# A change to a kernel

A Trainium2 kernel in raw Bass. Each change is traced through the code before it is run; then its result is given, and at the end why.

## The inputs

From the reference program:

~~~python
kernel_name = 'mk_xattn_ffn_d1_seqx_r4_129f37'
~~~

The reference program's inputs, by name, type and shape:

~~~text
x: float32 [4, 512, 512]
ctx_1024: float32 [4, 512, 256]
L0_xattn_Wq: float32 [128, 256]
L0_xattn_bq: float32 [128]
L0_xattn_Wk: float32 [128, 256]
L0_xattn_bk: float32 [128]
L0_ffn_gate_cp: float32 [8134]
L0_ffn_up_cp: float32 [8134]
L0_ffn_down_cp: float32 [8134]
~~~

## The kernel

This version passes the check below. Parts that the changes do not touch are left out, as marked.

~~~python
import numpy as np
import concourse.bass as bass
from concourse import mybir
from contextlib import ExitStack
BF16 = mybir.dt.np(mybir.dt.bfloat16)
B, TOK, HID, CTX, DK, INTER = 4, 512, 512, 256, 128, 2048
NCTRL = int(INTER * HID / 128.9)
STEP = (NCTRL - 1) / (INTER * HID - 1)
PERIOD = 1 / STEP
P = 128
NT = HID // P
CLS = 4
MT = INTER // P
G_NODES = 4 * CLS + 1
G_FN = 2 * G_NODES
G_K = 3 * G_FN
TAPS = 8
POWERS = 4
WROWS = TAPS * POWERS
# ... lines 20 to 25 left out
D_LIVE = 64
BLK = P // CLS
SHIFT = 7
STRIP = CLS * 2 * BLK
# ... lines 30 to 51 left out
def control(k):
    return np.clip(k, 0, NCTRL - 1)
def cell_residual(pos, left, right, knot):
    inside = (knot > left) & (knot < right)
    knot = np.where(inside, knot, right)
# ... lines 57 to 62 left out
def gate_layout():
    start = np.arange(INTER) * HID * STEP
    first = PERIOD * (1 - (start - np.floor(start)))
# ... lines 66 to 81 left out
    rows = np.stack([[np.flatnonzero((cls == a) & (down == w)) for w in range(CLS)] for a in range(CLS)])
    knot = np.rint(start + (offset + turn) * STEP).astype(np.int64)
    return nodes, cell, hidden, rows, knot, start
def blocks(w):
    return slice(w, w + 2) if w + 1 < CLS else slice(0, CLS, CLS - 1)
def constants():
    nodes, cell, hidden, rows, knot, start = gate_layout()
    c, at = {}, {}
    tiles = rows.transpose(1, 0, 2).reshape(MT, P)
    u = basis_at(hidden.astype(float), nodes)[0].reshape(CLS, P, G_FN)
    c["g_basis"] = np.tile(u.transpose(1, 0, 2)[:, :, None], (1, 1, 3, 1)).reshape(P, CLS * G_K).astype(np.float32)
# ... lines 93 to 99 stand in the diff
    pick = np.zeros((2, 2, 2, 32, CLS, 2, P))
    r2, r3 = np.zeros((P, INTER)), np.zeros((P, INTER))
    for a in range(CLS):
# ... lines 103 to 107 left out
        i = rows[a].ravel()
        place = ((knot[i] + (cell[h] // CLS)[:, None]) - start[i]) * PERIOD
# ... lines 110 to 163 left out
    return c, at, hidden, tiles
def xattn_spline_ffn_kernel(nc: bass.Bass, d, out: bass.AP):
# ... lines 166 to 168 left out
    with ctx:
        def sb(name, shape, dt, stack=ctx):
            return stack.enter_context(nc.sbuf_tensor(name, shape, dt))
        def sem(name):
            return ctx.enter_context(nc.semaphore(name))
# ... lines 174 to 180 stand in the diff
        eps = sb("eps", [P, NT], f32)
        ones = sb("ones", [P, 1, 1], f32)
        gu_r = [sb(f"{n}_r", [P, CLS, CLS * P], f32r) for n in ("gate", "up")]
        gu_v = [sb(f"{n}_v", [G_K, MT, P], f32r) for n in ("gate", "up")]
        d_v = sb("d_v", [P, 2, HID], f32r)
        d_u = sb("d_u", [P, MT, 2, P], f32r)
        ctxT = sb("ctxT", [P, CTX // P, TOK], f32)
        qk = sb("qk", [P, 2, TOK], f32)
        x = sb("x", [P, NT, HID], f32)
        xT = sb("xT", [P, NT, TOK], f32)
        xh = sb("xh", [P, NT, TOK], f32r)
        xl = sb("xl", [P, NT, TOK], f32r)
        prob = sb("prob", [P, NT, TOK], f32)
        ph = sb("ph", [P, NT, TOK], f32r)
        pl = sb("pl", [P, NT, TOK], f32r)
# ... lines 196 to 198 left out
        bst1, bst2 = sb("bst1", [P, NT, 6], f32), sb("bst2", [P, NT, 6], f32)
        mv1, mv2 = sb("mv1", [P, NT, 2], f32), sb("mv2", [P, NT, 2], f32)
# ... lines 201 to 211 stand in the diff
        win_h, win_hl = (sb(n, [P, INTER], bf16, prep) for n in ("win_h", "win_hl"))
# ... lines 213 to 219 stand in the diff
        again = ExitStack()
        sb("pad2", [P, MT * STRIP + 2 * CLS * G_K + 4 * HID + INTER], f32, again)
        rd3 = sb("rd3", [P, MT * STRIP], fp16, again)
        rd2 = sb("rd2", [P, MT * STRIP], fp16, again)
        again.close()
        d_r = sb("d_r", [P, MT, STRIP], f32r)
        ih = sb("ih", [P, MT, TOK], f32r)
        xres = sb("xres", [P, NT, HID], f32)
        inter = sb("inter", [P, 3, TOK], f32)
# ... lines 229 to 234 stand in the diff
            return row.rearrange("p (g r l) -> p g r l", g=CLS, r=CLS)[:, :, blocks(w)]
        def live(part, w):
            first, n = 2 * w, 16 if w + 1 < CLS else 15
            row = d_u[:, CLS * w:CLS * (w + 1), part]
            if w + 1 < CLS:
                return row.rearrange("p m (q e) -> p m q e", e=8)[:, :, :, first:first + 4]
            return row[:, :, first:first + 8 * n].rearrange("p m (q e) -> p m q e", e=8)[:, :, :, 0:4]
        def live_basis(w):
            n = 16 if w + 1 < CLS else 15
            return basis_f[:, CLS * w:CLS * (w + 1), 0:4 * n].rearrange("p m (q e) -> p m q e", e=4)
        def in_tiles(psum):
            return psum[0:G_K, :].rearrange("p (w n) -> p w n", w=CLS)
        bank = [ctx.enter_context(nc.psum_tensor(f"bank{n}", [P, 512], f32)) for n in range(8)]
        gbank, ubank, obank = bank[0:2], bank[2:4], bank[0:4]
        zgbank, zdbank = bank[4], bank[5]
        abank = bank[6:8]
        names = """wqk_in bqk_in ident_in basis_in ctx_in x_in xt_in win_in pick_in power_in coef_in r_in rd_in dnode_in dbasis_in
            knot_in out_stored
            consts_set du_zero win_hi win_split power_done node_mm node_hi node_done
            jump_sums jump_k2 jump_c jump_d jump_hi jump_split res_mm res_mul res_done
# ... lines 255 to 264 stand in the diff
            for t in range(2):
                st.softmax(0, t)
# ... lines 267 to 272 left out
                st.softmax(0, t)
            for r in range(2):
# ... lines 275 to 280 stand in the diff
            st.residual(1)
            for t in range(2):
# ... lines 283 to 310 left out
            st.xm(0, 2)
# ... lines 312 to 315 left out
            st.xm(0, 3)
            st.jumps()
            for r in range(8, 10):
                st.spread(r)
# ... lines 320 to 325 stand in the diff
            st.spread(10)
            st.cast_t(0, 1)
# ... lines 328 to 342 left out
            st.spread(15)
            for r in range(14, 16):
# ... lines 345 to 389 stand in the diff
            st.gate_up(b, 14)
# ... lines 391 to 396 stand in the diff
                st.softmax(a, 0)
                st.energy(a, 0)
            st.down_basis(b, 13)
            if a is not None:
# ... lines 401 to 405 left out
            if a is not None:
# ... lines 407 to 451 left out
        def program(eng, st):
            attention_only(st)
            with eng.Fori(0, B - 1) as b:
                ffn(st, b, b + 1)
            ffn(st, B - 1)
        block = ctx.enter_context(nc.Block())
        @block.sync
# ... lines 459 to 471 stand in the diff
            load(r3g[:], "g_r3", "r_in")
            load(power[:], "g_power", "power_in")
            load(coef[:].rearrange("p u a n -> p u (a n)"), "g_coef", "coef_in")
            load(g_low[:], "g_low", "coef_in")
            load(ident[:], "ident", "ident_in")
            sp.dma_start(xT[:], d["xT"][0]).then_inc(s["xt_in"], 16)
            sp.dma_start(x[:], d["x"][0]).then_inc(s["x_in"], 16)
# ... lines 479 to 487 stand in the diff
            def store(b, t):
                sp.wait_ge(s["out_added"], NT * b + t + 1)
                sp.dma_start(out[bass.ds(b, 1), t].rearrange("a p n -> (a p) n"), xres[:, t]).then_inc(s["out_stored"], 16)
            def fetch(src, b):
                return d[src][bass.ds(b, 1)].rearrange("a p t n -> (a p) t n")
            def batch(b, more):
                sp.wait_ge(s["xn2_done"], NT * (b + 1))
                sp.wait_ge(s["x1_kept"], b + 1)
                sp.dma_start(x[:], fetch("x", b + 1)).then_inc(s["x_in"], 16)
# ... lines 497 to 503 stand in the diff
            sp.wait_ge(s["qk_mm"], 2)
            sp.dma_start(ctxT[:], d["ctxT"][1]).then_inc(s["ctx_in"], 16)
            with sp.Fori(0, B - 2) as b:
                batch(b, True)
            batch(B - 2, False)
            for t in range(NT):
                store(B - 1, t)
            sp.wait_ge(s["out_stored"], 16 * NT * B + 1)
        @block.scalar
        def _(act):
            class Stages:
                def constants():
                    pass
                def split_windows(a):
                    c = slice(a * HID, (a + 1) * HID)
                    act.wait_ge(s["win_in"], 5 * 16)
                    nc.scalar.activation(win_h[:, c], win[:, c], ACT.Copy).then_inc(s["win_hi"], 1)
                def qk(b):
                    for n in range(2):
# ... lines 523 to 531 stand in the diff
                    pass
# ... lines 533 to 539 stand in the diff
                    pass
                def scale(b):
# ... lines 542 to 548 left out
                def split_prob(b, t):
                    act.wait_ge(s["pT_mm"], NT * b + t + 1)
                    nc.scalar.activation(ph[:, t], abank[t % 2][:], ACT.Copy).then_inc(s["ph_done"], 1)
                def split_x(b):
# ... lines 553 to 555 left out
                    nc.scalar.activation(xh[:], xT[:], ACT.Copy).then_inc(s["xh_done"], 1)
                def powers(a):
                    pass
                def node_weights(u):
                    n, a = u // CLS, u % CLS
                    act.wait_ge(s["node_mm"], u + 1)
                    nc.scalar.activation(gu_v[n][:, a:MT:CLS], in_tiles(bank[4 + u % 2]), ACT.Copy).then_inc(s["node_hi"], 1)
                def down_nodes():
                    act.wait_ge(s["dtap_sum"], 2)
                    nc.scalar.activation(d_v[:, 0], d_coef[:, 0], ACT.Copy).then_inc(s["dv_hi"], 1)
                def jump_inputs():
                    act.wait_ge(s["knot_in"], 32)
                    nc.scalar.activation(knots[:, 2], knots[:, 2], ACT.Copy, scale=0.75).then_inc(s["jump_k2"], 1)
                def jumps():
                    for k in range(2):
                        act.wait_ge(s["jump_d"], k + 1)
                        nc.scalar.activation(jump[k], (ja, jb)[k], ACT.Copy).then_inc(s["jump_hi"], 1)
                def down_factors():
                    act.wait_ge(s["dbasis_in"], 16)
                    act.wait_ge(s["du_zero"], 1)
                    for w in range(CLS):
                        nc.scalar.activation(live(0, w), live_basis(w), ACT.Copy).then_inc(s["du_hi"], 1)
                def xm(b, t):
                    pass
                def add_xm(b, t):
# ... lines 581 to 593 stand in the diff
                    act.wait_ge(s["zg_mm"], b + 1)
                    if isinstance(b, int) and b == 0 or not isinstance(b, int):
                        act.wait_ge(s["res_done"], RES)
                        act.wait_ge(s["du_done"], CLS)
                        act.wait_ge(s["dv_done"], 1)
                    nc.scalar.activation(zg[:], zgbank[0:G_K, :], ACT.Copy).then_inc(s["zg_hi"], 1)
                def gate_up(b, m):
                    pass
                def activate(b, m):
                    act.wait_ge(s["g_mm"], MT * b + m + 1)
# ... lines 604 to 619 stand in the diff
            V = nc.vector
            class Stages:
                def constants():
                    V.memset(eps[:], EPS)
                    V.memset(ones[:], 1.0).then_inc(s["out_stored"], 1)
                    V.memset(neghalf[:], -0.5).then_inc(s["consts_set"], 1)
                def split_windows(a):
                    c = slice(a * HID, (a + 1) * HID)
# ... lines 628 to 634 stand in the diff
                        last = V.bn_stats(bst1[:, t], x[:, t])
                    last.then_inc(s["stats1"], 1)
                    dve.wait_ge(s["consts_set"], 1)
                    dve.wait_ge(s["stats1"], b + 1)
                    for t in range(NT):
                        last = V.bn_aggr(mv1[:, t], bst1[:, t])
                    last.then_inc(s["mv1_done"], 1)
                def mean_shift(b):
                    dve.wait_ge(s["rstd1_done"], b + 1)
                    V.scalar_tensor_tensor(nmr1[:], mv1[:, :, 0], -1.0, rstd1[:], ALU.mult, ALU.mult).then_inc(s["nmr_done"], 1)
                def energy(b, t):
                    pass
                def softmax(b, t):
                    dve.wait_ge(s["energy_mm"], NT * b + t + 1)
                    V.tensor_reduce(nmax[:, t:t + 1], abank[t % 2][:], AX.X, ALU.max, negate=True).then_inc(s["max_done"], 1)
                def scale(b):
                    dve.wait_ge(s["exp_done"], NT * (b + 1))
                    V.reciprocal(rinv[:], rsum[:]).then_inc(s["rinv_done"], 1)
                    dve.wait_ge(s["rinv_done"], b + 1)
                    for t in range(NT):
                        V.tensor_scalar(prob[:, t], prob[:, t], rinv[:, t:t + 1], None, ALU.mult).then_inc(s["prob_done"], 1)
                def spread(r):
                    pass
                def residual(r):
# ... lines 659 to 666 left out
                    for k, part in enumerate((r2g, r3g) if r < 2 * CLS else (rd2, rd3)):
                        V.tensor_tensor(prod2[:, r % 2, k], bank[2 * (r % 2) + k][:], part[:, n * HID:(n + 1) * HID], ALU.mult).then_inc(s["res_mul"], 1)
                def prob_t(b, t):
# ... lines 670 to 678 stand in the diff
                def node_weights(u):
                    n, a = u // CLS, u % CLS
# ... lines 681 to 684 left out
                    V.scalar_tensor_tensor(part, part.bitcast(f32), g_low[:, 1:2], in_tiles(bank[4 + u % 2]), ALU.mult, ALU.add).then_inc(s["node_done"], 1)
                def down_nodes():
                    dve.wait_ge(s["dtap_mul"], 4)
                    V.tensor_tensor(d_coef[:, 0:2], d_coef[:, 0:2], d_coef[:, 2:4], ALU.add).then_inc(s["dtap_sum"], 1)
                    dve.wait_ge(s["dtap_sum"], 1)
                    V.tensor_tensor(d_coef[:, 0], d_coef[:, 0], d_coef[:, 1], ALU.add).then_inc(s["dtap_sum"], 1)
                    dve.wait_ge(s["dtap_sum"], 2)
                    dve.wait_ge(s["dv_hi"], 1)
                    V.tensor_tensor(d_v[:, 1], d_coef[:, 0], d_v[:, 0].bitcast(f32), ALU.subtract).then_inc(s["dv_done"], 1)
                def jump_inputs():
                    pass
                def jumps():
                    dve.wait_ge(s["jump_sums"], 4)
                    V.scalar_tensor_tensor(ja, jb, 2.0, ja, ALU.mult, ALU.add).then_inc(s["jump_d"], 1)
# ... lines 699 to 703 left out
                    for k in range(2):
                        dve.wait_ge(s["jump_hi"], k + 1)
                        V.tensor_tensor(jump[k][HALF:P], (ja, jb)[k][HALF:P], jump[k][HALF:P], ALU.subtract).then_inc(s["jump_split"], 1)
                def down_factors():
                    for w in range(CLS):
                        dve.wait_ge(s["du_hi"], w + 1)
                        V.tensor_tensor(live(1, w), live_basis(w), live(0, w).bitcast(f32), ALU.subtract).then_inc(s["du_done"], 1)
                def xm(b, t):
                    pass
                def add_xm(b, t):
                    dve.wait_ge(s["xm_scaled"], NT * b + t + 1)
                    V.tensor_tensor(x[:, t], x[:, t], xm_[:, t % 2], ALU.add).then_inc(s["x1_added"], 1)
                    dve.wait_ge(s["x1_added"], NT * b + t + 1)
                    V.bn_stats(bst2[:, t], x[:, t]).then_inc(s["stats2"], 1)
                    dve.wait_ge(s["consts_set"], 1)
                    dve.wait_ge(s["stats2"], NT * b + t + 1)
                    V.bn_aggr(mv2[:, t], bst2[:, t]).then_inc(s["mv2_done"], 1)
                    if t:
                        normalise(b, t - 1)
# ... lines 723 to 730 stand in the diff
                    dve.wait_ge(s["zg_hi"], b + 1)
                    V.scalar_tensor_tensor(zg[:], zg[:].bitcast(f32), g_low[:, 0:1], zgbank[0:G_K, :], ALU.mult, ALU.add).then_inc(s["zg_done"], 1)
                def gate_up(b, m):
                    pass
                def activate(b, m):
# ... lines 736 to 743 stand in the diff
                    dve.wait_ge(s["zd_hi"], b + 1)
                    V.tensor_tensor(zd[:, 1], zdbank[:], zd[:, 0].bitcast(f32), ALU.subtract).then_inc(s["zd_done"], 1)
                def down(b, t, tiles):
                    pass
                def down_tail(b, t):
                    dve.wait_ge(s["out_mm"], NT * b + t + 1)
                    dve.wait_ge(s["x1_kept"], b + 1)
                    V.tensor_tensor(xres[:, t], xres[:, t], obank[t][:], ALU.add).then_inc(s["out_added"], 1)
            def normalise(b, t):
                dve.wait_ge(s["rstd2_done"], NT * b + t + 1)
                V.tensor_scalar(xn2[:, t], x[:, t], mv2[:, t, 0:1], rstd2[:, t:t + 1], ALU.subtract, ALU.mult).then_inc(s["xn2_done"], 1)
            xm_ = xm
            program(dve, Stages)
        @block.gpsimd
        def _(pool):
            G = nc.gpsimd
            class Stages:
                def constants():
                    G.memset(d_u[:].bitcast(f32), 0.0).then_inc(s["du_zero"], 1)
                def split_windows(a):
# ... lines 764 to 769 stand in the diff
                    G.tensor_tensor(ve1[:], mv1[:, :, 1], eps[:], ALU.add).then_inc(s["ve1_done"], 1)
# ... lines 771 to 782 left out
                def residual(r):
                    pool.wait_ge(s["res_mul"], 2 * r + 2)
                    if r < 2 * CLS:
                        dst = gu_r[r // CLS][:, r % CLS]
# ... lines 787 to 792 stand in the diff
                    pass
# ... lines 794 to 797 left out
                def powers(a):
                    if a == 0:
                        pool.wait_ge(s["win_in"], 5 * 16)
                        pool.wait_ge(s["power_in"], 16)
                    c = slice(a * HID, (a + 1) * HID)
                    G.tensor_tensor(power[:, c], power[:, c], win[0:2 * WROWS, c], ALU.mult).then_inc(s["power_done"], 1)
# ... lines 804 to 822 left out
                def xm(b, t):
                    pass
                def add_xm(b, t):
                    pool.wait_ge(s["mv2_done"], NT * b + t + 1)
                    G.tensor_tensor(ve2[:, t:t + 1], mv2[:, t, 1:2], eps[:, t:t + 1], ALU.add).then_inc(s["ve2_done"], 1)
                    pool.wait_ge(s["ve2_done"], NT * b + t + 1)
                    G.tensor_tensor(rstd2[:, t:t + 1], ve2[:, t:t + 1], neghalf[:, t:t + 1], ALU.pow).then_inc(s["rstd2_done"], 1)
# ... lines 830 to 833 left out
                def project(b):
                    pool.wait_ge(s["res_done"], RES)
                    pool.wait_ge(s["du_done"], CLS)
                    pool.wait_ge(s["dv_done"], 1)
                    pool.wait_ge(s["x1_added"], NT * (b + 1))
                    pool.wait_ge(s["out_stored"], 16 * NT * b + 1)
                    G.tensor_tensor(xres[:], x[:], ones[:].broadcast_to([P, NT, HID]), ALU.mult).then_inc(s["x1_kept"], 1)
# ... lines 841 to 846 stand in the diff
                    G.tensor_tensor(il[:, m % 2], inter[:, m % 3], ih[:, m].bitcast(f32), ALU.subtract).then_inc(s["il_done"], 1)
# ... lines 848 to 857 left out
        def _(pe):
            mm = nc.tensor.matmul
            class Stages:
                def constants():
                    pe.wait_ge(s["wqk_in"], 2 * 16)
# ... lines 863 to 882 stand in the diff
                    pass
# ... lines 884 to 887 left out
                def spread(r):
# ... lines 889 to 896 left out
                    for k in range(2):
                        dst = bank[2 * (r % 2) + k]
                        if r < 2 * CLS:
                            c = slice(r % CLS * HID, (r % CLS + 1) * HID)
                            last = mm(dst[:], pick[:, r // CLS, r % CLS, k], win_hl[:, c], start=True, stop=True)
                        else:
                            for n in range(2):
                                m = 2 * (r - 2 * CLS) + n
                                last = mm(dst[:, n * STRIP:(n + 1) * STRIP], spread_[:, m], in_blocks(jump[k], m // CLS), start=True, stop=True)
                    last.then_inc(s["res_mm"], 1)
                def prob_t(b, t):
# ... lines 908 to 912 left out
                    for m in range(NT):
                        last = nc.tensor.transpose(abank[t % 2][:, m * P:(m + 1) * P], prob[:, m, t * P:(t + 1) * P], ident[:])
# ... lines 915 to 937 left out
                def xm(b, t):
# ... lines 939 to 944 left out
                    for n in range(NT):
                        mm(abank[t % 2][:], xh[:, n, c], ph[:, n], start=n == 0, stop=False)
                        mm(abank[t % 2][:], xh[:, n, c], pl[:, n], start=False, stop=False)
                        last = mm(abank[t % 2][:], xl[:, n, c], ph[:, n], start=False, stop=n == NT - 1)
                    last.then_inc(s["xm_mm"], 1)
                def add_xm(b, t):
                    pass
                def norm_t(b, t):
                    if t == 0:
# ... lines 954 to 971 stand in the diff
                    if m == 0:
                        pe.wait_ge(s["zg_done"], b + 1)
                        pe.wait_ge(s["xn2r_done"], NT * (b + 1))
                        pe.wait_ge(s["res_done"], RES)
                        pe.wait_ge(s["du_done"], CLS)
                        pe.wait_ge(s["dv_done"], 1)
                    for n, (dst, read) in enumerate(((gbank, "silu_done"), (ubank, "mult_done"))):
                        if m >= 2:
                            pe.wait_ge(s[read], MT * b + m - 1)
                        mm(dst[m % 2][:], gu_r[n][:, a, w * P:(w + 1) * P], xn2r[:, a], start=True, stop=False)
# ... lines 982 to 987 stand in the diff
                        pe.wait_ge(s["zd_done"], b)
                    pe.wait_ge(s["ih_done"], MT * b + m + 1)
                    mm(zdbank[:], d_u[:, m, 0], ih[:, m], start=m == 0, stop=False)
                    mm(zdbank[:], d_u[:, m, 1], ih[:, m], start=False, stop=False)
                    pe.wait_ge(s["il_done"], MT * b + m + 1)
                    mm(zdbank[:], d_u[:, m, 0], il[:, m % 2], start=False, stop=m == MT - 1).then_inc(s["zd_mm"], 1)
                def down_split(b):
                    pass
                def down(b, t, tiles):
                    if t == 0:
                        if tiles[0] == 0:
                            pe.wait_ge(s["silu_done"], MT * b + MT - 1)
                        pe.wait_ge(s["ih_done"], MT * b + tiles[-1] + 1)
                    if t == 1:
                        pe.wait_ge(s["mult_done"], MT * (b + 1))
                    for m in tiles:
                        mm(in_blocks(obank[t][:], m // CLS), ih[:, m, t * P:(t + 1) * P], d_r[:, m], start=m == 0, stop=False, skip_group_check=True)
                def down_tail(b, t):
                    if t == 0:
                        pe.wait_ge(s["zd_done"], b + 1)
                    for z, v in ((0, 0), (0, 1), (1, 0)):
                        last = mm(obank[t][:], zd[:, z, t * P:(t + 1) * P], d_v[:, v], start=False, stop=(z, v) == (1, 0), skip_group_check=True)
                    last.then_inc(s["out_mm"], 1)
            qk_, spread_ = qk, spread
            program(pe, Stages)
def kernel(x, ctx_1024, L0_xattn_Wq, L0_xattn_bq, L0_xattn_Wk, L0_xattn_bk, L0_ffn_gate_cp, L0_ffn_up_cp, L0_ffn_down_cp):
    import concourse.bacc as bacc
    from concourse.bass_utils import run_bass_kernel_spmd
    c, at, hidden, _ = constants()
    x, ctx_1024, wq, bq, wk, bk, gate, up, down = (np.asarray(a) for a in (
        x, ctx_1024, L0_xattn_Wq, L0_xattn_bq, L0_xattn_Wk, L0_xattn_bk, L0_ffn_gate_cp, L0_ffn_up_cp, L0_ffn_down_cp))
    x, context = x[:, :, hidden], ctx_1024[:, hidden]
    def tiled(a):
        return a.reshape(*a.shape[:-2], -1, P, a.shape[-1]).swapaxes(-3, -2)
# ... lines 1022 to 1027 stand in the diff
    nc = bacc.Bacc("TRN2", target_bir_lowering=False, num_devices=1)
    d = {k[3:]: nc.dram_tensor(k, v.shape, mybir.dt.from_np(v.dtype), kind="ExternalInput").ap() for k, v in arrays.items()}
    out = nc.dram_tensor("out", (B, NT, P, HID), mybir.dt.float32, kind="ExternalOutput").ap()
# ... lines 1031 to 1033 left out
    return np.ascontiguousarray(got.reshape(B, TOK, HID)[:, :, back])
~~~

## The check

Each version is built for the chip and then run in the instruction-level simulator with its race detector on. The run must end, and the outputs must be finite and agree with the reference within bounds. A version can fail by a data race, a semaphore race, a deadlock, NaN or inf, wrong values, a read of memory that it has not written, or a refusal by the build. The simulator fills memory that was never written with NaN and refuses most reads of bytes that still belong to an earlier tile. The race detector takes semaphore waits and drains, with what follows from them, as order. Queue order serves between TensorE's matmuls and transposes, except in the row-tile case below; on another engine it does not order a compute instruction's write after an earlier compute instruction's read, whatever the distance. It also counts as data races, when nothing orders them, two engines on one PSUM bank and 32-partition quadrant, reads included; two matmuls from different row tiles of one tiling mode into one bank and quadrant; and two Pool instructions in which different Q7 cores both read or both write the same 16 partitions, the cores being counted from each operand's start partition. A wait on an engine's compute instruction covers its earlier compute instructions. Most reads of SBUF or PSUM bytes last written under another tensor's name are refused, padding included.

## Change 1, to the kernel above

~~~diff
--- before.py
+++ after.py
@@ -93,7 +93,7 @@
     part = np.arange(G_K) // G_FN
     c["g_low"] = np.stack([-1.0 * (part == 1), -1.0 * (part == 2)], -1).astype(np.float32)
     byclass = rows.reshape(INTER)
-    at["g_win"] = np.tile(control(knot[byclass] + np.arange(-2, TAPS - 2)[:, None]), (POWERS, 1))
+    at["g_win"] = at["g_node"] = np.tile(control(knot[byclass] + np.arange(-2, TAPS - 2)[:, None]), (POWERS, 1))
     power = np.zeros((POWERS, TAPS, INTER))
     coef = np.zeros((2, 2, WROWS, CLS, G_K))
     jump = {2: np.array([0.5, -1, 0, 1, -0.5]), 3: np.array([0.5, -2, 3, -2, 0.5])}
@@ -174,7 +174,8 @@
         wqk = sb("wqk", [P, 2, CTX // P, DK], f32)
         bqk = sb("bqk", [DK, 2], f32)
         ident = sb("ident", [P, P], f32)
-        g_basis = sb("g_basis", [P, CLS, G_K], f32)
+        wqk_h, wqk_l = (sb(f"wqk_{n}", [P, 2, CTX // P, DK], f32r) for n in "hl")
+        g_basis_h, g_basis_l = (sb(f"g_basis_{n}", [P, CLS, G_K], f32r) for n in "hl")
         g_low = sb("g_low", [G_K, 2], f32)
         g_winlow = sb("g_winlow", [P, 1], f32)
         neghalf = sb("neghalf", [P, NT], f32)
@@ -201,11 +202,13 @@
         ve1, ve2 = sb("ve1", [P, NT], f32), sb("ve2", [P, NT], f32)
         rstd1, rstd2 = sb("rstd1", [P, NT], f32), sb("rstd2", [P, NT], f32)
         nmr1 = sb("nmr1", [P, NT], f32)
-        xn2, xn2T, xn2r, xm = xT, prob, xh, qk
+        xn2, xn2r, xn2l, xm = xT, xh, pl, qk
+        g_basis = qk[:].rearrange("p a n -> p (a n)")[:, 0:CLS * G_K].rearrange("p (a n) -> p a n", a=CLS)
+        ctx_h, ctx_l = xl[:, 0:2], xl[:, 2:4]
         prep = ExitStack()
         power = sb("power", [2 * WROWS, INTER], f32, prep)
         pick = sb("pick", [P, 2, CLS, 2, P], bf16, prep)
-        sb("pad", [P, MT * STRIP - INTER - CLS * 2 * P], f32, prep)
+        basis_f = sb("basis_f", [P, MT, D_LIVE], f32, prep)
         coef = sb("coef", [2 * WROWS, 2, CLS, G_K], f32, prep)
         prod2 = sb("prod2", [P, 2, 2, HID], f32, prep)
         win = sb("win", [P, INTER], f32, prep)
@@ -213,7 +216,6 @@
         r2g, r3g = (sb(n, [P, INTER], fp16, prep) for n in ("r2g", "r3g"))
         knots = sb("knots", [P, 5, HID], f32, prep)
         spread = sb("spread", [P, MT, P], bf16, prep)
-        basis_f = sb("basis_f", [P, MT, D_LIVE], f32, prep)
         d_coef = sb("d_coef", [P, 4, HID], f32, prep)
         d_pt = sb("d_pt", [P, 4, HID], f32, prep)
         prep.close()
@@ -229,6 +231,7 @@
         il = sb("il", [P, 2, TOK], f32r)
         zd = sb("zd", [P, 2, TOK], f32r)
         zg = sb("zg", [G_K, TOK], f32r)
+        qk_h, qk_l = sb("qk_h", [P, 2, TOK], f32r), zd
         ja, jb = (win[:, n * HID:(n + 1) * HID] for n in range(2))
         jump = [knots[:, 3 + n, 0:HID // 2].bitcast(bf16) for n in range(2)]
         def in_blocks(row, w):
@@ -255,10 +258,13 @@
             dtap_mul dtap_sum dv_hi dv_done du_hi du_done
             qk_mm qk_done energy_mm max_done exp_done rinv_done prob_done pT_mm ph_done pl_done
             stats1 mv1_done ve1_done rstd1_done nmr_done xh_done xsplit_done xm_mm xm_scaled x1_added
-            stats2 mv2_done ve2_done rstd2_done xn2_done xn2T_mm xn2t_copied xn2r_done
+            stats2 mv2_done ve2_done rstd2_done xn2_done xn2T_mm xn2r_done xn2l_done
+            wqk_hi wqk_split basis_hi basis_split ctx_hi ctx_split qkl_done
             x1_kept zg_mm zg_hi zg_done g_mm u_mm silu_done mult_done ih_done il_done zd_mm zd_hi zd_done
             out_mm out_added"""
         s = {n: sem(n) for n in names.split()}
+        def first(b):
+            return isinstance(b, int) and b == 0
         def attention_only(st):
             st.constants()
             st.qk(0)
@@ -275,6 +281,7 @@
                 st.spread(r)
             st.residual(0)
             st.scale(0)
+            st.split_basis()
             for u in range(2):
                 st.node_weights(u)
             st.spread(2)
@@ -320,6 +327,7 @@
             st.add_xm(0, 2)
             st.add_xm(0, 3)
             st.down_factors()
+            st.split_weights()
             st.cast_t(0, 0)
             st.norm_t(0, 0)
             st.residual(8)
@@ -345,45 +353,60 @@
                 st.residual(r)
         def ffn(st, b, a=None):
             st.project(b)
-            for m in range(2):
-                st.activate(b, m)
+            st.activate(b, 0)
+            st.activate(b, 1)
+            st.round_inter(b, 0)
             if a is not None:
+                st.split_ctx(a)
                 st.qk(a)
             st.gate_up(b, 0)
             st.activate(b, 2)
+            st.round_inter(b, 1)
             for m in range(1, 3):
                 st.gate_up(b, m)
             st.activate(b, 3)
+            st.round_inter(b, 2)
             st.gate_up(b, 3)
             st.activate(b, 4)
+            st.round_inter(b, 3)
             st.down_basis(b, 0)
             st.gate_up(b, 4)
             st.down_basis(b, 1)
             st.activate(b, 5)
+            st.round_inter(b, 4)
             st.gate_up(b, 5)
             st.activate(b, 6)
+            st.round_inter(b, 5)
             st.down_basis(b, 2)
             st.activate(b, 7)
+            st.round_inter(b, 6)
             st.gate_up(b, 6)
             st.down_basis(b, 3)
             st.gate_up(b, 7)
             st.down_basis(b, 4)
             st.gate_up(b, 8)
             st.down_basis(b, 5)
-            for m in range(8, 10):
-                st.activate(b, m)
+            st.activate(b, 8)
+            st.round_inter(b, 7)
+            st.activate(b, 9)
+            st.round_inter(b, 8)
             st.gate_up(b, 9)
             st.activate(b, 10)
+            st.round_inter(b, 9)
             st.down_basis(b, 6)
             st.gate_up(b, 10)
             st.down_basis(b, 7)
             st.gate_up(b, 11)
             st.down_basis(b, 8)
-            for m in range(11, 13):
-                st.activate(b, m)
+            st.activate(b, 11)
+            st.round_inter(b, 10)
+            st.activate(b, 12)
+            st.round_inter(b, 11)
             st.gate_up(b, 12)
-            for m in range(13, 15):
-                st.activate(b, m)
+            st.activate(b, 13)
+            st.round_inter(b, 12)
+            st.activate(b, 14)
+            st.round_inter(b, 13)
             st.down_basis(b, 9)
             st.gate_up(b, 13)
             st.down_basis(b, 10)
@@ -391,6 +414,8 @@
             st.down_basis(b, 11)
             st.gate_up(b, 15)
             st.activate(b, 15)
+            st.round_inter(b, 14)
+            st.round_inter(b, 15)
             st.down_basis(b, 12)
             if a is not None:
                 st.split_x(a)
@@ -459,13 +484,18 @@
         def _(sp):
             def load(dst, name, signal):
                 sp.dma_start(dst, d[name]).then_inc(s[signal], 16)
+            def load_window(n, name):
+                rows = d[name].rearrange("(r q) n -> r (q n)", q=P // WROWS)
+                sp.dma_start(win[WROWS * n:WROWS * (n + 1), :], rows).then_inc(s["win_in"], 16)
             load(wqk[:, 1], "wkT", "wqk_in")
             load(wqk[:, 0], "wqT", "wqk_in")
             sp.dma_start(ctxT[:], d["ctxT"][0]).then_inc(s["ctx_in"], 16)
             load(bqk[:, 0:1], "bq", "bqk_in")
             load(bqk[:, 1:2], "bk", "bqk_in")
-            for n, name in enumerate(("g_win", "u_win", "g_win", "u_win")):
-                load(win[32 * n:32 * n + 32, :], name, "win_in")
+            load_window(0, "g_node")
+            load_window(1, "u_node")
+            load(win[64:96, :], "g_win", "win_in")
+            load(win[96:128, :], "u_win", "win_in")
             load(g_winlow[:], "g_winlow", "win_in")
             load(pick[:].rearrange("p u a k n -> p u (a k n)"), "g_pick", "pick_in")
             load(r2g[:], "g_r2", "r_in")
@@ -479,9 +509,10 @@
             load(knots[:].rearrange("p w n -> p (w n)"), "d_knot", "knot_in")
             load(spread[:].rearrange("p m n -> p (m n)"), "d_spread", "knot_in")
             load(basis_f[:].rearrange("p m n -> p (m n)"), "d_basis", "dbasis_in")
-            load(g_basis[:].rearrange("p a n -> p (a n)"), "g_basis", "basis_in")
             load(d_coef[:].rearrange("p k n -> p (k n)"), "d_coef", "dnode_in")
             load(d_pt[:].rearrange("p k n -> p (k n)"), "d_node", "dnode_in")
+            sp.wait_ge(s["energy_mm"], NT)
+            load(g_basis.rearrange("p a n -> p (a n)"), "g_basis", "basis_in")
             sp.wait_ge(s["res_mul"], 4 * CLS)
             load(rd2[:], "d_r2", "rd_in")
             load(rd3[:], "d_r3", "rd_in")
@@ -497,7 +528,7 @@
                 sp.wait_ge(s["xn2T_mm"], NT * (b + 1))
                 sp.dma_start(xT[:], fetch("xT", b + 1)).then_inc(s["xt_in"], 16)
                 if more:
-                    sp.wait_ge(s["qk_mm"], 2 * b + 4)
+                    sp.wait_ge(s["ctx_split"], b + 1)
                     sp.dma_start(ctxT[:], fetch("ctxT", b + 2)).then_inc(s["ctx_in"], 16)
                 for t in range(NT):
                     store(b, t)
@@ -523,9 +554,19 @@
                         act.wait_ge(s["qk_mm"], 2 * b + n + 1)
                         if n == 0:
                             act.wait_ge(s["bqk_in"], 2 * 16)
-                            if not (isinstance(b, int) and b == 0):
-                                act.wait_ge(s["x1_added"], NT * b)
-                        nc.scalar.activation(qk_[:, n], abank[n][:], ACT.Identity, bias=bqk[:, n:n + 1]).then_inc(s["qk_done"], 1)
+                            act.wait_ge(s["energy_mm"], NT * b)
+                        dst = qk if first(b) else qk_h
+                        nc.scalar.activation(dst[:, n], abank[n][:], ACT.Identity, bias=bqk[:, n:n + 1]).then_inc(s["qk_done"], 1)
+                def split_ctx(b):
+                    act.wait_ge(s["ctx_in"], 16 * (b + 1))
+                    act.wait_ge(s["xm_mm"], NT * b)
+                    nc.scalar.activation(ctx_h, ctxT[:], ACT.Copy).then_inc(s["ctx_hi"], 1)
+                def split_weights():
+                    act.wait_ge(s["wqk_in"], 2 * 16)
+                    nc.scalar.activation(wqk_h[:], wqk[:], ACT.Copy).then_inc(s["wqk_hi"], 1)
+                def split_basis():
+                    act.wait_ge(s["basis_in"], 16)
+                    nc.scalar.activation(g_basis_h[:], g_basis, ACT.Copy).then_inc(s["basis_hi"], 1)
                 def stats(b):
                     pass
                 def energy(b, t):
@@ -533,7 +574,7 @@
                 def softmax(b, t):
                     act.wait_ge(s["max_done"], NT * b + t + 1)
                     if t == 0 and not (isinstance(b, int) and b == 0):
-                        act.wait_ge(s["zg_mm"], b)
+                        act.wait_ge(s["pT_mm"], NT * b)
                     nc.scalar.activation(prob[:, t], abank[t % 2][:], ACT.Exp, bias=nmax[:, t:t + 1],
                                          accum_out=rsum[:, t:t + 1]).then_inc(s["exp_done"], 1)
                 def mean_shift(b):
@@ -581,13 +622,14 @@
                     act.wait_ge(s["xm_mm"], NT * b + t + 1)
                     if t == 0:
                         act.wait_ge(s["nmr_done"], b + 1)
+                        act.wait_ge(s["basis_split"], 1)
                     if t >= 2:
                         act.wait_ge(s["x1_added"], NT * b + t - 1)
                     nc.scalar.activation(xm_[:, t % 2], abank[t % 2][:], ACT.Identity, bias=nmr1[:, t:t + 1],
                                          scale=rstd1[:, t:t + 1]).then_inc(s["xm_scaled"], 1)
                 def cast_t(b, t):
                     act.wait_ge(s["xn2T_mm"], NT * b + t + 1)
-                    nc.scalar.activation(xn2T[:, t], abank[t % 2][:], ACT.Copy).then_inc(s["xn2t_copied"], 1)
+                    nc.scalar.activation(xn2r[:, t], abank[t % 2][:], ACT.Copy).then_inc(s["xn2r_done"], 1)
                 def norm_t(b, t):
                     pass
                 def project(b):
@@ -604,16 +646,20 @@
                     if m >= 3:
                         act.wait_ge(s["il_done"], MT * b + m - 2)
                     nc.scalar.activation(inter[:, m % 3], gbank[m % 2][:], ACT.Silu).then_inc(s["silu_done"], 1)
+                def round_inter(b, m):
+                    act.wait_ge(s["mult_done"], MT * b + m + 1)
+                    nc.scalar.activation(ih[:, m], inter[:, m % 3], ACT.Copy).then_inc(s["ih_done"], 1)
                 def down_basis(b, m):
                     pass
                 def down_split(b):
                     act.wait_ge(s["zd_mm"], MT * (b + 1))
+                    act.wait_ge(s["energy_mm"], NT * (b + 1) if isinstance(b, int) and b == B - 1 else NT * (b + 2))
                     nc.scalar.activation(zd[:, 0], zdbank[:], ACT.Copy).then_inc(s["zd_hi"], 1)
                 def down(b, t, tiles):
                     pass
                 def down_tail(b, t):
                     pass
-            qk_, xm_ = qk, xm
+            xm_ = xm
             program(act, Stages)
         @block.vector
         def _(dve):
@@ -628,7 +674,22 @@
                     dve.wait_ge(s["win_hi"], a + 1)
                     V.scalar_tensor_tensor(win_hl[:, c], win_h[:, c], g_winlow[:], win[:, c], ALU.mult, ALU.add).then_inc(s["win_split"], 1)
                 def qk(b):
-                    pass
+                    if first(b):
+                        return
+                    dve.wait_ge(s["out_mm"], NT * (b - 1))
+                    for n in range(2):
+                        dve.wait_ge(s["bqk_in"], 2 * 16)
+                        dve.wait_ge(s["qk_done"], 2 * b + n + 1)
+                        V.scalar_tensor_tensor(qk_l[:, n], abank[n][:], bqk[:, n:n + 1], qk_h[:, n].bitcast(f32), ALU.add, ALU.subtract).then_inc(s["qkl_done"], 1)
+                def split_ctx(b):
+                    dve.wait_ge(s["ctx_hi"], b)
+                    V.tensor_tensor(ctx_l, ctxT[:], ctx_h.bitcast(f32), ALU.subtract).then_inc(s["ctx_split"], 1)
+                def split_weights():
+                    dve.wait_ge(s["wqk_hi"], 1)
+                    V.tensor_tensor(wqk_l[:], wqk[:], wqk_h[:].bitcast(f32), ALU.subtract).then_inc(s["wqk_split"], 1)
+                def split_basis():
+                    dve.wait_ge(s["basis_hi"], 1)
+                    V.tensor_tensor(g_basis_l[:], g_basis, g_basis_h[:].bitcast(f32), ALU.subtract).then_inc(s["basis_split"], 1)
                 def stats(b):
                     dve.wait_ge(s["x_in"], 16 * (b + 1))
                     for t in range(NT):
@@ -670,9 +731,12 @@
                     pass
                 def split_prob(b, t):
                     dve.wait_ge(s["ph_done"], NT * b + t + 1)
+                    if t == 0 and not first(b):
+                        dve.wait_ge(s["zg_mm"], b)
                     V.tensor_tensor(pl[:, t], abank[t % 2][:], ph[:, t].bitcast(f32), ALU.subtract).then_inc(s["pl_done"], 1)
                 def split_x(b):
                     dve.wait_ge(s["xh_done"], b + 1)
+                    dve.wait_ge(s["qk_mm"], 2 * b + 2)
                     V.tensor_tensor(xl[:], xT[:], xh[:].bitcast(f32), ALU.subtract).then_inc(s["xsplit_done"], 1)
                 def powers(a):
                     pass
@@ -723,8 +787,8 @@
                     if t == NT - 1:
                         normalise(b, t)
                 def cast_t(b, t):
-                    dve.wait_ge(s["xn2t_copied"], NT * b + t + 1)
-                    V.tensor_copy(xn2r[:, t], xn2T[:, t]).then_inc(s["xn2r_done"], 1)
+                    dve.wait_ge(s["xn2r_done"], NT * b + t + 1)
+                    V.tensor_tensor(xn2l[:, t], abank[t % 2][:], xn2r[:, t].bitcast(f32), ALU.subtract).then_inc(s["xn2l_done"], 1)
                 def norm_t(b, t):
                     pass
                 def project(b):
@@ -736,8 +800,8 @@
                     dve.wait_ge(s["silu_done"], MT * b + m + 1)
                     dve.wait_ge(s["u_mm"], MT * b + m + 1)
                     V.tensor_tensor(inter[:, m % 3], inter[:, m % 3], ubank[m % 2][:], ALU.mult).then_inc(s["mult_done"], 1)
-                    dve.wait_ge(s["mult_done"], MT * b + m + 1)
-                    V.tensor_copy(ih[:, m], inter[:, m % 3]).then_inc(s["ih_done"], 1)
+                def round_inter(b, m):
+                    pass
                 def down_basis(b, m):
                     pass
                 def down_split(b):
@@ -764,6 +828,12 @@
                     pass
                 def qk(b):
                     pass
+                def split_ctx(b):
+                    pass
+                def split_weights():
+                    pass
+                def split_basis():
+                    pass
                 def stats(b):
                     pool.wait_ge(s["consts_set"], 1)
                     pool.wait_ge(s["mv1_done"], b + 1)
@@ -787,6 +857,8 @@
                     else:
                         if r == 2 * CLS:
                             pool.wait_ge(s["node_mm"], 2 * CLS)
+                        if r == 2 * CLS + 6:
+                            pool.wait_ge(s["du_done"], CLS)
                         dst = d_r[:, 2 * (r - 2 * CLS):2 * (r - 2 * CLS) + 2].rearrange("p m n -> p (m n)")
                     G.tensor_tensor(dst, prod2[:, r % 2, 0], prod2[:, r % 2, 1], ALU.add).then_inc(s["res_done"], 1)
                 def prob_t(b, t):
@@ -841,6 +913,8 @@
                 def gate_up(b, m):
                     pass
                 def activate(b, m):
+                    pass
+                def round_inter(b, m):
                     pool.wait_ge(s["ih_done"], MT * b + m + 1)
                     if m >= 2:
                         pool.wait_ge(s["zd_mm"], MT * b + m - 1)
@@ -863,20 +937,46 @@
                 def split_windows(a):
                     pass
                 def qk(b):
-                    pe.wait_ge(s["ctx_in"], 16 * (b + 1))
-                    pe.wait_ge(s["xn2t_copied"], NT * b)
+                    if first(b):
+                        pe.wait_ge(s["ctx_in"], 16)
+                    else:
+                        pe.wait_ge(s["ctx_split"], b)
+                        pe.wait_ge(s["wqk_split"], 1)
+                        pe.wait_ge(s["xn2l_done"], NT * b)
                     for n in range(2):
                         for c in range(CTX // P):
-                            last = mm(abank[n][:], wqk[:, n, c], ctxT[:, c], start=c == 0, stop=c == CTX // P - 1)
+                            start, stop = c == 0, c == CTX // P - 1
+                            if first(b):
+                                last = mm(abank[n][:], wqk[:, n, c], ctxT[:, c], start=start, stop=stop)
+                            else:
+                                mm(abank[n][:], wqk_h[:, n, c], ctx_h[:, c], start=start, stop=False)
+                                mm(abank[n][:], wqk_l[:, n, c], ctx_h[:, c], start=False, stop=False)
+                                last = mm(abank[n][:], wqk_h[:, n, c], ctx_l[:, c], start=False, stop=stop)
                         last.then_inc(s["qk_mm"], 1)
+                def split_ctx(b):
+                    pass
+                def split_weights():
+                    pass
+                def split_basis():
+                    pass
                 def stats(b):
                     pass
                 def energy(b, t):
                     if t == 0:
-                        pe.wait_ge(s["qk_done"], 2 * b + 2)
+                        if first(b):
+                            pe.wait_ge(s["qk_done"], 2)
+                        else:
+                            pe.wait_ge(s["qkl_done"], 2 * b)
                     if t >= 2:
                         pe.wait_ge(s["exp_done"], NT * b + t - 1)
-                    mm(abank[t % 2][:], qk_[:, 0, t * P:(t + 1) * P], qk_[:, 1], start=True, stop=True).then_inc(s["energy_mm"], 1)
+                    c = slice(t * P, (t + 1) * P)
+                    if first(b):
+                        last = mm(abank[t % 2][:], qk_[:, 0, c], qk_[:, 1], start=True, stop=True)
+                    else:
+                        mm(abank[t % 2][:], qk_h[:, 0, c], qk_h[:, 1], start=True, stop=False)
+                        mm(abank[t % 2][:], qk_l[:, 0, c], qk_h[:, 1], start=False, stop=False)
+                        last = mm(abank[t % 2][:], qk_h[:, 0, c], qk_l[:, 1], start=False, stop=True)
+                    last.then_inc(s["energy_mm"], 1)
                 def softmax(b, t):
                     pass
                 def mean_shift(b):
@@ -954,18 +1054,21 @@
                         pe.wait_ge(s["xn2_done"], NT * (b + 1))
                         pe.wait_ge(s["xm_scaled"], NT * (b + 1))
                     if t >= 2:
-                        pe.wait_ge(s["xn2t_copied"], NT * b + t - 1)
+                        pe.wait_ge(s["xn2l_done"], NT * b + t - 1)
                     for l in range(NT):
                         last = nc.tensor.transpose(abank[t % 2][:, l * P:(l + 1) * P], xn2[:, l, t * P:(t + 1) * P], ident[:])
                     last.then_inc(s["xn2T_mm"], 1)
                 def cast_t(b, t):
                     pass
                 def project(b):
-                    pe.wait_ge(s["xn2t_copied"], NT * (b + 1))
+                    pe.wait_ge(s["xn2r_done"], NT * (b + 1))
                     pe.wait_ge(s["node_done"], 2 * CLS)
-                    pe.wait_ge(s["basis_in"], 16)
+                    pe.wait_ge(s["basis_split"], 1)
                     for a in range(CLS):
-                        last = mm(zgbank[0:G_K, :], g_basis[:, a], xn2T[:, a], start=a == 0, stop=a == CLS - 1)
+                        pe.wait_ge(s["xn2l_done"], NT * b + a + 1)
+                        mm(zgbank[0:G_K, :], g_basis_h[:, a], xn2r[:, a], start=a == 0, stop=False)
+                        mm(zgbank[0:G_K, :], g_basis_l[:, a], xn2r[:, a], start=False, stop=False)
+                        last = mm(zgbank[0:G_K, :], g_basis_h[:, a], xn2l[:, a], start=False, stop=a == CLS - 1)
                     last.then_inc(s["zg_mm"], 1)
                 def gate_up(b, m):
                     w, a = m // CLS, m % CLS
@@ -982,6 +1085,8 @@
                     for n, (dst, done) in enumerate(((gbank, "g_mm"), (ubank, "u_mm"))):
                         mm(dst[m % 2][:], gu_v[n][:, m], zg[:], start=False, stop=True).then_inc(s[done], 1)
                 def activate(b, m):
+                    pass
+                def round_inter(b, m):
                     pass
                 def down_basis(b, m):
                     if m == 0:
@@ -1022,6 +1127,7 @@
     arrays = dict(
         c, x=tiled(x), xT=tiled(x.swapaxes(1, 2)), ctxT=tiled(context.swapaxes(1, 2)),
         wqT=tiled(wq.T), wkT=tiled(wk.T), bq=bq.reshape(DK, 1), bk=bk.reshape(DK, 1),
+        g_node=gate[at["g_node"]].reshape(P, -1), u_node=up[at["g_node"]].reshape(P, -1),
         g_win=gate[at["g_win"]], u_win=up[at["g_win"]],
         d_node=down[at["d_node"]].reshape(P, -1), d_knot=down[at["d_knot"]].reshape(P, -1))
     arrays = {f"in_{k}": np.ascontiguousarray(v) for k, v in arrays.items()}
~~~

### Trace

1. Hunks in order.
- `at["g_node"]` shares the `g_win` index table.
- f32 `g_basis` goes; `wqk_h/l` and `g_basis_h/l` (f32r) come.
- Aliases: `xn2r` = `xh`, `xn2l` = `pl`, `g_basis` a view of `qk`, `ctx_h/l` the halves of `xl`, `qk_l` = `zd`. `basis_f` replaces `pad`. `qk_h` is allocated after `zg`.
- New semaphores for these splits; `xn2t_copied` goes.
- `attention_only` gains `split_basis` and `split_weights`.
- `ffn` gains `round_inter` after the activations, and `split_ctx(a)` before `qk(a)`.
- SP: window loads, a later `g_basis` load, ctxT reload on `ctx_split`.
- ACT, DVE, Pool and PE bodies for all of these; banks 6 and 7 (`abank`) and 4 (`zgbank`).
- Host arrays `g_node` and `u_node`.

2. Window loads. `gate[at["g_node"]]` is 32 x 2048, reshaped to 128 x 512; `"(r q) n -> r (q n)"` with q=4 restores 32 x 2048. `win_in` still gets five increments of 16, so `5 * 16` holds. Closed.

3. Space, in bytes per partition.
- Permanent: wqk 2048, bqk 8, ident 512, wqk_h/l 4096, g_basis_h/l 3264, gu_r 16384, gu_v 16384, d_v 4096, d_u 16384, ctxT 4096, qk 4096, and seven [4,512] f32 buffers 57344, in all 128712.
- Prep, in words: power 2048, pick 1024, basis_f 1024, coef 816, prod2 2048, win 2048, win_h/hl 2048, r2g/r3g 2048, knots 2560, spread 1024, d_coef 2048, d_pt 2048, in all 20784, or 83136 bytes.
- Sum 211848; the Trainium skill's SBUF page gives about 208 KiB usable. That leaves about 1,000 for the small tensors, whose printed ones take some 400. Lines 196 to 198 are left out, so the exact total is not formed; no overflow shows.

4. Overlay after prep, in words.
- d_r is 0-4096, so its last quarter lies on `basis_f` (3072-4096). Pool residual r=14 writes from 3072 on, after `pool.wait_ge(s["du_done"], CLS)`, which follows every read of `basis_f`. Closed.
- ih 4096-12288, xres to 14336, inter to 15872, il to 16896, zd to 17920, zg to 18432, qk_h to 19456. d_coef is 16688-18736 and d_pt 18736-20784, so zd and qk_h overlay those two. ACT `project` waits `dv_done` before `qk(a)` writes qk_h; DVE writes qk_l after `qk_done`, which inherits that wait. Closed.

5. Does the `g_basis` view of `qk` collide with energies or `xm`? SP waits `energy_mm` at NT=4 before the load. ACT reads after `basis_in`, DVE after `basis_hi`, and `add_xm` at t=0 waits `basis_split`. Closed. In later batches ACT's write to `xm_[:, 0]` follows `nmr_done` at b+1, which covers DVE's earlier additions from `xm_`. Closed.

6. `xn2r` and `xn2l`. ACT fills xh after `xn2T_mm`; those transposes follow the xm matmuls on PE. DVE then subtracts into pl after `xn2r_done`, and PE reuses a bank only after `xn2l_done`. The next writer of pl waits `zg_mm`. prob no longer holds xn2T, so its `pT_mm` wait suffices. The DVE subtraction has one PSUM input, which the PSUM page of the Trainium skill allows. Closed.

7. `ctx_h/l` in xl. ACT waits `xm_mm` at NT*a, so the old xl reads are over; DVE `split_x` waits `qk_mm` at 2a+2 before overwriting. In SP's `batch`, ctxT is reloaded only after `ctx_split` at b+1. Memory order is good. Whether the producer can be reached in time is a separate question.

8. First trip of the loop, b=0, a=1. Every compute engine runs the same `ffn` list: project(0), activate(0,0), activate(0,1), round_inter(0,0), split_ctx(1), qk(1), gate_up(0,0). The bodies on each queue are:
- PE: project matmuls; activate, round_inter and split_ctx are `pass`; then qk(1). `first(b)` is false, since the loop value is not an int, so PE meets `pe.wait_ge(s["ctx_split"], b)` with value 1. gate_up(0,0) stands behind it.
- ACT: project, then activate(0,0) with `act.wait_ge(s["g_mm"], MT * b + m + 1)`, value 1. split_ctx(1) stands behind activate 0, activate 1 and round_inter 0.
- DVE: project, then activate(0,0) with `silu_done` at 1 and `u_mm` at 1. Its split_ctx also stands behind both activations.

9. Can `g_mm` reach 1 without PE passing qk(1)? It is incremented only in `gate_up` by `.then_inc(s[done], 1)`; PE `project` increments only `zg_mm`, and `attention_only` works on batch 0 before any FFN. The first `gate_up(b, 0)` is listed after `st.qk(a)`. So `g_mm` is 0 when PE stops.

10. Can `ctx_split` reach 1 otherwise? Its one increment is in DVE `split_ctx`, after `ctx_hi`, whose one increment is in ACT `split_ctx`. The name is new with this change, and the only call is in `ffn` after `round_inter(b, 0)`. No call prepares batch 1 before the loop.

11. The cycle: PE waits for `ctx_split` from DVE; DVE waits for `silu_done` from ACT, and its split would need `ctx_hi` from ACT anyway; ACT waits for `g_mm` from PE. ACT's queue is strict FIFO by the Trainium skill's PSUM page, and a blocked wait lets nothing later through. Before the change PE `qk` waited only for `ctx_in` and `xn2t_copied`, both available then, so listing `activate` ahead of `gate_up` was harmless.

12. Remaining places. `qk_l` in zd: DVE waits `out_mm` at NT*(a-1), and `down_split` waits `energy_mm` at NT*(b+2). Where the energies stand relative to `down_split` lies in left-out lines; no verdict is needed there. `round_inter` on ACT reads inter after `mult_done`, and Pool subtracts after `ih_done`; activate(3) follows round_inter(0), so that spacing is sound.

13. Weighing. Overlays, reuse waits and counts close where printed. The stall in steps 8 to 11 is reached on the first loop trip on every schedule, before any batch is stored. The forecast is a hang: PE in qk(1), ACT and DVE in activate(0,0).

Verdict before the run: it deadlocks (chance of passing: 2 in 100).

### Result

The version deadlocked.

~~~text
DeadlockException: Deadlock detected!
simulate(): machine quiescent with 7 timeline(s) still parked — deadlock:
  Core 0: ACT waits for PE, PE waits for DVE, DVE waits for ACT.
  The program has branches, so an instruction said to be still to come may never run.
  Core 0: ACT is stuck at I-272 (Activation, kernel.py:648): g_mm (Sem179) is 0 and must be >= 1. PE I-1560 (Matmult, kernel.py:1086) would add 1, but comes 17 instructions after I-1540, where PE is stuck; 31 more instructions would add to it.
  Core 0: PE is stuck at I-1540 (EventSemaphore, just before kernel.py:952): ctx_split (Sem173) is 0 and must be >= 1. DVE I-767 (TensorTensor, kernel.py:686) would add 1, but comes 5 instructions after I-759, where DVE is stuck.
  Core 0: DVE is stuck at I-759 (EventSemaphore, just before kernel.py:802): silu_done (Sem181) is 0 and must be >= 1. ACT I-272 (Activation, kernel.py:648) would add 1, but ACT is stuck at it; 31 more instructions would add to it.
  Core 0: PL is stuck at I-1142 (TensorTensor, kernel.py:921): ih_done (Sem183) is 0 and must be >= 1. ACT I-278 (Activation, kernel.py:651) would add 1, but comes 3 instructions after I-272, where ACT is stuck; 31 more instructions would add to it.
  Core 0: SP is stuck at I-2263 (FusedRegOps, just before kernel.py:532): ctx_split (Sem173) is 0 and must be >= 1. DVE I-767 (TensorTensor, kernel.py:686) would add 1, but comes 5 instructions after I-759, where DVE is stuck.
~~~

## Trying a fix

Steps 8 to 11 found this fault: the stuck waits are ACT on g_mm at 0, PE on ctx_split at 0 and DVE on silu_done at 0. The ctxT split must be listed ahead of the first activation, on ACT and DVE alike.

~~~diff
--- before.py
+++ after.py
@@ -354,9 +354,10 @@
         def ffn(st, b, a=None):
             st.project(b)
+            if a is not None:
+                st.split_ctx(a)
             st.activate(b, 0)
             st.activate(b, 1)
             st.round_inter(b, 0)
             if a is not None:
-                st.split_ctx(a)
                 st.qk(a)
             st.gate_up(b, 0)
~~~

ACT and DVE now split ctxT before they wait for g_mm and silu_done; the split needs only ctx_in, xm_mm and ctx_hi, all reachable then. PE passes qk(1) and reaches gate_up(0, 0). The counts and the guards on xl are unchanged, and no space is added. The remaining risk is a second fault behind the hang, above all the wait of down_split for energy_mm, whose place against the energies rests on left-out lines. Chance of passing: 83 in 100.

The patched version passed the check.

The pass confirms that the cycle is gone and that `down_split` gets past its `energy_mm` wait; the patched version was not run on a chip. The patch cures the fault. It gives up placing the first two activations ahead of the split on ACT and DVE. "must be listed ahead of the first activation" is too strong: by the printed waits, listing `st.qk(a)` after `gate_up(b, 1)` would also break the cycle.

## Why change 1 failed

The deciding rule comes from the code: each engine's stream is in order, and a wait cannot be met by an increment that stands behind it in a cycle of such waits. The Trainium skill's PSUM page calls the ScalarE and VectorE queues strict FIFO and says that MATMULs start in program order, so a chip would hang too (not run).

The trace in hindsight. Steps 8 to 11 decided it and hold against the message. The sums of step 3 recount to 128712, 83136 and 211848 bytes, but the total was left open because of left-out lines; the failing version was built and ran, so space was no obstacle. Step 10 holds, since `split_ctx` is new and the diff adds its one call. Step 12 left the reuse of `zd` by `qk_l` open on left-out lines; the patched version keeps those lines and passed the check, which settles that doubt for the checker only. The trace named no second fault, and the run showed none.

To carry over. When a change makes one engine wait for a new stage run by other engines, check in each engine's own order what stands ahead of that stage, and whether any of it needs, directly or through another engine, work that the waiting engine issues only after the wait.
